# A change to a kernel

A Trainium2 kernel in raw Bass for eight cores. Each change is traced through the code before it is run; then its result is given, and at the end why.

## The inputs

From the reference program:

~~~python
kernel_name = 'mk_seq_preln_d1_jaxref_1024_38ab86'
~~~

The reference program's inputs, by name, type and shape, before any split over the cores:

~~~text
L0_attn_x: float32 [4, 4096, 1024]
L0_attn_log_A: float32 [1024, 64]
L0_attn_B_param: float32 [1024, 64]
L0_attn_C_param: float32 [1024, 64]
L0_attn_D_param: float32 [1024]
L0_attn_log_dt: float32 [1024]
L0_attn_ln_gamma: float32 [1024]
L0_attn_ln_beta: float32 [1024]
L0_attn_W_out: float32 [1024, 1024]
L0_attn_b_out: float32 [1024]
L0_ffn_gate_w: float32 [16, 1024]
L0_ffn_gate_b: float32 [16]
L0_ffn_We1: float32 [16, 1024, 512]
L0_ffn_be1: float32 [16, 512]
L0_ffn_We2: float32 [16, 512, 1024]
L0_ffn_be2: float32 [16, 1024]
L0_ffn_We3: float32 [16, 1024, 512]
L0_ffn_be3: float32 [16, 512]
L0_ffn_ws1: float32 [1024, 1024]
L0_ffn_bs1: float32 [1024]
L0_ffn_ws2: float32 [1024, 1024]
L0_ffn_bs2: float32 [1024]
L0_ffn_ws3: float32 [1024, 1024]
L0_ffn_bs3: float32 [1024]
~~~

## The kernel

This version passes the check below. Parts that the changes do not touch are left out, as marked.

~~~python
import numpy as np
from contextlib import ExitStack
import concourse.bass as bass
import concourse.mybir as mybir
from concourse.bass_utils import run_bass_kernel_spmd
F32 = mybir.dt.float32
I32 = mybir.dt.int32
AF = mybir.ActivationFunctionType
ALU = mybir.AluOpType
AXX = mybir.AxisListType.X
D, N, Q, TOK = 1024, 64, 128, 2048
NT = TOK // 128
NB = 64
EPS = 1e-5
NE, IC = 16, 512
NSLOT = 40
NRUN = 27
NID = 96
W1C, W2C = 9216, 5120
SKIP = 4096.0
E2S = 132
S_SUM, S_SQ, S_MU, S_V1, S_S, S_NB, S_Q1, S_MR = 0, 32, 64, 96, 128, 160, 192, 208
S_SUM3, S_SQ3, S_MU3, S_R33 = 224, 240, 256, 272
S_T0, S_T1, S_T2 = 288, 320, 352
LNB = ((0, 2), (2, 6), (6, 12), (12, 20), (20, 28), (28, 32))
RT_OR, RT_SC, RT_T, RT_S1, RT_S2, RT_SEL = 0, 256, 512, 768, 1024, 1280
RT_MX, RT_SM, RT_RS, RT_GS, RT_RK, RT_GT = 1536, 1552, 1568, 1584, 1648, 1712
RT_PT, RT_CA, RT_CB = 1792, 2304, 2688
RT_NBK, RT_IA, RT_IB, RT_BASE, RT_PF = 3072, 3088, 3120, 3152, 3168
RT_EID, RT_EQ, RT_CM, RT_C48 = 0, 128, 3296, 3200
NCONST = 14
BASE = 16512
class Seq:
    def __init__(self, sem):
        self.sem = sem
        self.n = 0
    def up(self):
        self.n += 1
        return self.sem
def sorted_id(j):
    return (j % 3) * NRUN + j // 3
def build_nc():
    nc = bass.Bass("TRN2", target_bir_lowering=False)
    def ain(name, shape):
        return nc.dram_tensor(name, shape, F32, kind="ExternalInput").ap()
    def internal(name, shape):
        return nc.dram_tensor(name, shape, F32, kind="Internal").ap()
# ... lines 48 to 53 left out
    wc1a = ain("wc1a", [NE * 128, 4096]); wc1b = ain("wc1b", [NE * 128, W1C - 4096]); wc2 = ain("wc2", [NE * 128, W2C])
    ws1 = ain("ws1", [D, D]); ws2 = ain("ws2", [D, D]); ws3 = ain("ws3", [D, D])
    eye = ain("eye", [128, 128]); mk = ain("mk", [128, 128])
    io = ain("io", [128, E2S]);
# ... lines 58 to 64 left out
    out = nc.dram_tensor("out", [TOK, D], F32, kind="ExternalOutput").ap()
    lad = internal("lad", [128, 512])
    ytd = internal("ytd", [D, TOK])
    xb1d = internal("xb1d", [TOK, D])
    xfd = internal("xfd", [TOK, D])
    partd = internal("partd", [TOK, D])
    xt3d = internal("xt3d", [128, 4096])
    xsd = internal("xsd", [NSLOT * 128, D])
    ysd = internal("ysd", [NSLOT * 128, D])
    with ExitStack() as stack:
        def at(name, off, cols, dt=F32):
            return nc.alloc_sbuf_tensor_at(name, [128, cols], dt, offset=BASE + 4 * off)
        def sem(name):
            return stack.enter_context(nc.semaphore(name))
        U = at("U", 0, 32768)
        GAM = at("GAM", 36864, 1024); BET = at("BET", 37888, 1024); JNK = at("JNK", 38912, 1024)
        GW = at("GW", 39936, 1024)
        P1A = at("P1A", 40960, 512); P1T = at("P1T", 41472, 512); P1B = at("P1B", 41984, 512)
        P1C = at("P1C", 42496, 512); P2A = at("P2A", 43008, 512); P2T = at("P2T", 43520, 512)
        MB = [at("MB%d" % i, 32768 + 3072 * i, 3072) for i in range(2)]
        E2 = [at("E2%d" % i, 38912 + 1056 * i, 1056) for i in range(2)]
        GP = [at("GP%d" % i, 41024 + 1024 * i, 1024) for i in range(4)]
        LAB = [at("LAB%d" % i, 45120 + 1024 * i, 1024) for i in range(2)]
        SEV = at("SEV", 47168, 256); STT = at("STT", 47424, 256)
        CF = [at("CF%d" % i, 47680 + 256 * i, 256) for i in range(2)]
        HB = [at("HB%d" % i, 48192 + 264 * i, 264) for i in range(2)]
        YST = [at("YST%d" % i, 48720 + 512 * i, 512) for i in range(2)]
        LA = at("LA", 49744, 512); CB = at("CB", 50256, 512); A128 = at("A128", 50768, 512)
        MK = at("MK", 51280, 128); IO = at("IO", 51408, E2S)
        JB = at("JB", 51576, 1); FLC = at("FLC", 51584, 1)
        KE = at("KE", 51592, 128); KGB = at("KGB", 51720, NE); bcol = at("bcol", 51736, 32)
        gwT = at("gwT", 51768, 256); STA = at("STA", 52024, 416); LTS = at("LTS", 52440, 128)
        ONE = at("ONE", 52568, 128); I48 = at("I48", 52712, 48)
        ERV = at("ERV", 52760, 16); PCL = at("PCL", 52776, 1); IDX = at("IDX", 51280, NID, I32); K32 = at("K32", 51544, 32)
        POS = at("POS", 52832, 32, I32); WTS = at("WTS", 52864, 32); DCL = at("DCL", 52896, 8)
        ZB = at("ZB", 52904, 256)
        XT = [at("XT%d" % i, 16384 + 4096 * i, 4096) for i in range(4)]
        XF = [at("XF%d" % i, 40960 + 1024 * i, 1024) for i in range(2)]
        XB1 = [at("XB1%d" % i, 43008 + 1024 * i, 1024) for i in range(2)]
        XL = [at("XL%d" % i, 45056 + 1024 * i, 1024) for i in range(3)]
        BO = at("BO", 48128, 1024); BS2 = at("BS2", 49152, 1024)
        WS1 = at("WS1", 32768, 8192); WS3 = [at("WS3%d" % i, 4096 * i, 4096) for i in range(2)]
        WS2 = at("WS2", 8192, 8192)
        HTS = at("HTS", 41984, 4096); SIL = at("SIL", 46080, 1024); ZST = at("ZST", 47104, 2048)
        XFB = at("XFB", 49152, 2048); RT = at("RT", 47104, 4096); LG = at("LG", 50432, 512)
        X1 = [at("X1a", 16384, W1C), at("X1b", 32768, W1C), at("X1c", 5120, W1C)]
        X2 = [at("X2a", 25600, W2C), at("X2b", 0, W2C), at("X2c", 41984, W2C)]
        XTE = at("XTE", 30720, 1024)
        XS = [at("XS0", 31744, 1024), at("XS1", 49152, 1024)]
        YB = [at("YB0", 50176, 1024), at("YB1", 47104, 1024)]
        T1E = at("T1E", 48128, 512); SLE = at("SLE", 48640, 512)
        HE = at("HE", 14336, 512); HTE = at("HTE", 14848, 512)
        XT3 = at("XT3", 5120, 4096)
        V1 = [at("V1a", 20480, 4096), at("V1b", 9216, 4096)]
        V3 = [at("V3a", 32768, 4096), at("V3b", 16384, 4096)]
        V2 = [at("V2a", 25600, 4096), at("V2b", 41984, 4096)]
        H2 = at("H2", 36864, 4096); SIL2 = at("SIL2", 48128, 1024)
        G1 = [at("G1a", 0, 1024), at("G1b", 1024, 1024), at("G1c", 2048, 1024)]
        G2 = [at("G2a", 3072, 1024), at("G2b", 4096, 1024), at("G2c", 40960, 1024)]
        PT = [at("PTa", 15360, 1024), at("PTb", 30720, 1024), at("PTc", 31744, 1024)]
        ACC = [at("ACC0", 13312, 1024), at("ACC1", 46080, 1024), at("ACC2", 29696, 1024),
               at("ACC3", 24576, 1024)]
        OST = [at("OST0", 47104, 1024), at("OST1", 50176, 1024)]
        PS = [stack.enter_context(nc.psum_tensor("ps%d" % i, [128, 512], F32))
              for i in range(4)]
        PY = [stack.enter_context(nc.psum_tensor("py%d" % i, [128, 1024], F32))
              for i in range(2)]
        def bank(i):
            return PS[i][:, :] if i < 4 else PY[(i - 4) // 2][:, (i % 2) * 512:(i % 2) * 512 + 512]
        ld_const = sem("ld_const"); ld_p1 = sem("ld_p1"); ld_gam = sem("ld_gam")
        ld_x = [sem("ld_x%d" % i) for i in range(len(LNB))]
        st_lad = sem("st_lad"); ld_lab = [sem("ld_lab%d" % i) for i in range(2)]
        st_y = [sem("st_y%d" % i) for i in range(2)]; st_zero = sem("st_zero")
# ... lines 138 to 149 left out
        ld_e2 = [sem("ld_e2%d" % i) for i in range(3)]
        ld_xs = [sem("ld_xs%d" % i) for i in range(2)]
        st_ys = [sem("st_ys%d" % i) for i in range(2)]
        ld_v13 = [sem("ld_v13a"), sem("ld_v13b")]; ld_v2 = [sem("ld_v2a"), sem("ld_v2b")]
        ld_g = [sem("ld_g%d" % i) for i in range(3)]
        ld_pt = [sem("ld_pt%d" % i) for i in range(3)]
# ... lines 156 to 176 left out
        t_xe = sem("t_xe"); s_xe = sem("s_xe"); t_l1 = sem("t_l1"); v_t1 = sem("v_t1")
        s_sl = sem("s_sl"); v_t3 = sem("v_t3"); v_he = sem("v_he"); t_he = sem("t_he")
        s_he = sem("s_he"); t_l2 = sem("t_l2"); v_ye = sem("v_ye")
        v_ga = sem("v_ga"); v_cb = sem("v_cb")
# ... lines 181 to 183 left out
        def x_src(j):
            src = xo if j < NT else xg
            return src[(j % NT) * 128:(j % NT + 1) * 128, :]
        def u_tile(j):
            c = NT + j if j < NT else j - NT
            return U[:, c * 1024:c * 1024 + 1024]
        def batch_of(j):
            return max(k for k in range(len(LNB)) if LNB[k][0] <= j)
        def wot_block(dcc, h):
            o = (dcc * 2 + h) * 1024
            return U[:, o:o + 512]
        def yg_block(tt, dcc):
            return bass.AP(U, dcc * 2048 + 512 + 256 * (tt % 2), [[32768, 128], [1024, 2], [1, 256]])
        def yg_tile(tt, dcc, k):
            o = (dcc * 2 + k // 2) * 1024 + 512 + 256 * (tt % 2) + (k % 2) * 128
            return U[:, o:o + 128]
        def block_rows(ten, j):
            i = sorted_id(j)
            return ten[i * 64:(i + 1) * 64, :]
        def side(i):
            return slice(64 * i, 64 * i + 64)
        def half_buf(ten, j):
            return ten[:, (j % 2) * 1024:(j % 2) * 1024 + 1024]
        def rows(ten, j):
            return ten[j * 128:(j + 1) * 128, :]
        @block.tensor
        def pe_program(t):
            def tr(dst, src, ident, first, last):
                return t.matmul(dst, src, ident, is_transpose=True, start=first, stop=last,
                                skip_group_check=True)
# ... lines 214 to 218 left out
            def kernels(b):
# ... lines 220 to 222 left out
                for g in range(4):
                    for nh in range(2):
                        k = 2 * g + nh
                        for q in range(4):
                            r = slice(32 * q, 32 * q + 32)
                            past = E2[b % 2][r, k * E2S:k * E2S + 128]
                            ins = t.matmul(PS[q][:, g * 128:g * 128 + 128], past,
# ... lines 230 to 246 left out
            def across(b):
                t.wait_ge(v_sc, b + 1)
                for g in range(4):
                    for nh in range(2):
                        k = 2 * g + nh
                        o = (g // 2) * 512 + (g % 2) * 192
                        for q in range(4):
                            r = slice(32 * q, 32 * q + 32)
                            ins = t.matmul(PY[b % 2][r, o:o + 128],
                                           HB[b % 2][r, 7 + k * 32:39 + k * 32],
# ... lines 257 to 271 left out
            def by_features(j):
                t.wait_ge(v_xf, j + 1)
                if j > 0:
                    t.wait_ge(s_xt, j)
                for hb in range(2):
                    for k in range(4):
                        o = (hb * 4 + k) * 128
                        ins = tr(bank(6 + hb)[:, k * 128:(k + 1) * 128], XF[j % 2][:, o:o + 128], KE[:, :],
                                 k == 0, k == 3)
                ins.then_inc(t_xt, 1)
            def direct(tt, dcc):
                n = tt * 8 + dcc
                if n >= 2:
                    t.wait_ge(v_yd, n - 1)
                for k in range(4):
                    o = (NT + tt * 4 + k) * 1024 + dcc * 128
                    ins = tr(bank(4 + n % 2)[:, k * 128:(k + 1) * 128], U[:, o:o + 128], KE[:, :],
                             k == 0, k == 3)
                ins.then_inc(t_ut, 1)
# ... lines 291 to 309 left out
            def up1(u):
                g, ic = u // 8, u % 8
                for dcc in range(8):
                    w0 = dcc * 1024 + ic * 128
                    t.matmul(PS[u % 2][:, :], WS1[:, w0:w0 + 128], XT[g][:, dcc * 512:dcc * 512 + 512],
                             start=dcc == 0, stop=dcc == 7, skip_group_check=True)
            def up3(u):
                g, ic = u // 8, u % 8
                for dcc in range(8):
                    w3 = dcc * 512 + (ic % 4) * 128
                    ins = t.matmul(PS[2 + u % 2][:, :], WS3[ic // 4][:, w3:w3 + 128],
                                   XT[g][:, dcc * 512:dcc * 512 + 512], start=dcc == 0,
                                   stop=dcc == 7, skip_group_check=True)
                ins.then_inc(t_hs, 1)
# ... lines 324 to 373 left out
                            ins = t.matmul(bank(4 + 2 * (n % 2) + h),
                                           HTS[:, ic * 512 + k * 128:ic * 512 + k * 128 + 128],
                                           WS2[:, ic * 1024 + h * 512:ic * 1024 + h * 512 + 512],
                                           start=ic == 0, stop=ic == 7, skip_group_check=True)
                    ins.then_inc(t_zs, 1)
            def rows_by_features(s):
                t.wait_ge(ld_xs[s % 2], 32 * (s // 2 + 1))
                if s == 0:
                    t.wait_ge(v_hs, 24)
                else:
                    t.wait_ge(s_xe, 2 * s)
                for hb in range(2):
                    for k in range(4):
                        o = hb * 512 + k * 128
                        ins = tr(PS[hb][:, k * 128:(k + 1) * 128], XS[s % 2][:, o:o + 128], KE[:, :],
                                 k == 0, k == 3)
                    ins.then_inc(t_xe, 1)
            def second(s):
                t.wait_ge(s_he, s + 1)
                if s == 0:
                    t.wait_ge(v_zs, 12)
                else:
                    t.wait_ge(v_ye, s)
                for i in range(2):
                    t.wait_ge(ld_e2[(2 * s + i) % 3], 16 * ((2 * s + i) // 3 + 1))
                for ic in range(4):
                    for h in range(2):
                        o = ic * 1024 + h * 512
                        for i in range(2):
                            ins = t.matmul(bank(5 + h)[side(i), :], HTE[:, ic * 128 + 64 * i:ic * 128 + 64 * i + 64],
                                           X2[(2 * s + i) % 3][:, o:o + 512], start=ic == 0, stop=ic == 3,
                                           tile_position=(0, 64 * i), skip_group_check=True)
                ins.then_inc(t_l2, 1)
            rows_by_features(0)
            for s in range(NSLOT):
                if s > 0:
                    t.wait_ge(v_he, s)
                for c in range(8):
                    if c % 4 == 0:
                        for i in range(2):
                            t.wait_ge((ld_e1a, ld_e1b)[c // 4][(2 * s + i) % 3], 16 * ((2 * s + i) // 3 + 1))
                        t.wait_ge(s_xe, 2 * s + c // 4 + 1)
                    for h in range(2):
                        o = (c // 4) * 4096 + h * 2048 + (c % 4) * 512
                        for i in range(2):
                            ins = t.matmul(PS[2 + h][side(i), :], XTE[:, c * 128 + 64 * i:c * 128 + 64 * i + 64],
                                           X1[(2 * s + i) % 3][:, o:o + 512], start=c == 0, stop=c == 7,
                                           tile_position=(0, 64 * i), skip_group_check=True)
                    if c == 3:
                        ins.then_inc(t_l1a, 1)
                ins.then_inc(t_l1, 1)
                if s + 1 < NSLOT:
                    rows_by_features(s + 1)
                if s > 0:
                    second(s - 1)
                else:
                    t.wait_ge(v_zs, 12)
                t.wait_ge(v_he, s + 1)
                for k in range(4):
                    ins = tr(bank(4)[:, k * 128:(k + 1) * 128], HE[:, k * 128:(k + 1) * 128], KE[:, :],
                             k == 0, k == 3)
                ins.then_inc(t_he, 1)
            second(NSLOT - 1)
            t.wait_ge(s_xe, 2 * NSLOT)
            for u in range(8):
                hf, ic4 = 1 - u // 4, u % 4
                if u % 4 == 0:
                    t.wait_ge(ld_v13[hf], 48 if hf == 1 else 32)
                if u >= 2:
                    t.wait_ge(v_h2, u - 1)
                for dcc in range(8):
                    w0 = dcc * 512 + ic4 * 128
                    mov = XT3[:, dcc * 512:dcc * 512 + 512]
                    t.matmul(PS[u % 2][:, :], V1[hf][:, w0:w0 + 128], mov, start=dcc == 0,
                             stop=dcc == 7, skip_group_check=True)
                    ins = t.matmul(PS[2 + u % 2][:, :], V3[hf][:, w0:w0 + 128], mov, start=dcc == 0,
                                   stop=dcc == 7, skip_group_check=True)
                ins.then_inc(t_h2, 1)
            t.wait_ge(ld_v2[0], 16)
            t.wait_ge(ld_v2[1], 16)
            t.wait_ge(v_ye, NSLOT)
            for k in range(4):
                if k >= 2:
# ... lines 457 to 469 left out
        def act_program(s):
            for k in range(len(LNB)):
                a, e = LNB[k]
                s.wait_ge(ld_x[k], 16 * (e - a))
# ... lines 474 to 490 left out
            def decays(b):
                s.wait_ge(p_ar, b + 1)
                s.activation(E2[b % 2][:, :], E2[b % 2][:, :], AF.Exp).then_inc(s_e2, 1)
            def entries(b):
                s.wait_ge(ld_lab[b % 2], 16 * (b // 2 + 1))
                if b >= 2:
                    s.wait_ge(t_it, b - 1)
                s.activation(bass.AP(MB[b % 2], 128, [[3072, 128], [192, 16], [1, 64]]), LAB[b % 2][:, :],
                             AF.Exp, scale=JB[:, 0:1]).then_inc(s_bt, 1)
            def outputs(b):
                s.wait_ge(t_in, b + 1)
                if b >= 2:
                    s.wait_ge(st_y[b % 2], 64 * (b // 2))
                s.copy(YST[b % 2][:, :], bass.AP(PY[b % 2], 0, [[1024, 128], [512, 2], [192, 2], [1, 128]])
                       ).then_inc(s_y, 1)
            def carries(b):
                if b >= 2:
                    s.wait_ge(v_sc, b - 1)
                s.copy(bass.AP(CF[b % 2], 1, [[256, 128], [32, 8], [1, 31]]),
                       bass.AP(A128, b * 8, [[512, 128], [1, 8], [0, 31]])).then_inc(s_cf, 1)
# ... lines 511 to 536 left out
                def features(j):
                    s.wait_ge(t_xt, j + 1)
                    for hb in range(2):
                        o = hb * 2048 + (j % 4) * 128
                        ins = s.copy(bass.AP(XT[j // 4], o, [[4096, 128], [512, 4], [1, 128]]), bank(6 + hb))
                    ins.then_inc(s_xt, 1)
# ... lines 543 to 559 left out
            for u in range(24):
                ic = u % 8
                s.wait_ge(t_hs, u + 1)
                if u >= 2:
                    s.wait_ge(v_hs, u - 1)
                else:
                    s.wait_ge(p_xb, NT)
                s.activation(SIL[:, (u % 2) * 512:(u % 2) * 512 + 512], PS[u % 2][:, :], AF.Silu,
# ... lines 568 to 571 left out
            def rows_out(s_):
                for hb in range(2):
                    s.wait_ge(t_xe, 2 * s_ + hb + 1)
                    s.copy(XTE[:, hb * 512:hb * 512 + 512], PS[hb][:, :]).then_inc(s_xe, 1)
            rows_out(0)
            for n in range(NSLOT):
                s.wait_ge(v_t1, n + 1)
                if n > 0:
                    s.wait_ge(v_he, n)
                s.activation(SLE[:, :], T1E[:, :], AF.Silu).then_inc(s_sl, 1)
                if n + 1 < NSLOT:
                    rows_out(n + 1)
                s.wait_ge(t_he, n + 1)
                s.copy(HTE[:, :], bank(4)).then_inc(s_he, 1)
            for u in range(8):
# ... lines 587 to 590 left out
                else:
                    s.wait_ge(v_he, NSLOT)
                c = 8 + hf * 4 + ic4
                s.activation(SIL2[:, (u % 2) * 512:(u % 2) * 512 + 512], PS[u % 2][:, :], AF.Silu,
                             bias=bcol[:, c:c + 1], scale=1.0).then_inc(s_h2, 1)
        @block.vector
        def dve_program(v):
            seq = Seq(v_seq)
            def done(ins):
                ins.then_inc(seq.up(), 1)
                v.wait_ge(v_seq, seq.n)
            def st(c0, k):
                return STA[:, c0 + LNB[k][0]:c0 + LNB[k][1]]
            def variances(k):
                v.wait_ge(s_stat, 2 * LNB[k][1])
                v.tensor_scalar_mul(st(S_MU, k), st(S_SUM, k), 1.0 / D).then_inc(seq.up(), 1)
                done(v.scalar_tensor_tensor(st(S_T0, k), st(S_SUM, k), 1.0 / D / D, st(S_SUM, k), ALU.mult, ALU.mult))
                done(v.scalar_tensor_tensor(st(S_V1, k), st(S_SQ, k), 1.0 / D, st(S_T0, k), ALU.mult,
                                            ALU.subtract))
                done(v.tensor_scalar(st(S_T0, k), st(S_V1, k), 1.0 + EPS, EPS * EPS, ALU.mult, ALU.add))
                v.reciprocal(st(S_T1, k), st(S_T0, k)).then_inc(v_rin, 1)
            def factors(k):
                v.wait_ge(s_rt, k + 1)
                done(v.tensor_tensor(st(S_T1, k), st(S_S, k), st(S_S, k), ALU.mult))
                done(v.tensor_tensor(st(S_T1, k), st(S_T0, k), st(S_T1, k), ALU.mult))
                done(v.tensor_scalar(st(S_T1, k), st(S_T1, k), -0.5, 1.5, ALU.mult, ALU.add))
                done(v.tensor_tensor(st(S_S, k), st(S_S, k), st(S_T1, k), ALU.mult))
            def applied(k):
                for j in range(LNB[k][0], LNB[k][1]):
                    v.scalar_tensor_tensor(u_tile(j), u_tile(j), STA[:, S_MU + j:S_MU + j + 1], GAM[:, :],
                                           ALU.subtract, ALU.mult).then_inc(v_gm, 1)
                for j in range(LNB[k][0], LNB[k][1]):
                    v.wait_ge(v_gm, j + 1)
                    v.scalar_tensor_tensor(u_tile(j), u_tile(j), STA[:, S_S + j:S_S + j + 1], BET[:, :],
                                           ALU.mult, ALU.add).then_inc(u_ok, 1)
            def gate_weights():
                v.memset(gwT[:, :], 0.0).then_inc(seq.up(), 1)
                for i in range(2):
                    v.memset(CF[i][:, :], 0.0).then_inc(v_cf, 1)
                    v.memset(HB[i][:, 0:8], 0.0).then_inc(v_hb, 1)
                v.wait_ge(v_seq, seq.n)
                v.wait_ge(t_gw, 1)
                v.tensor_copy(bass.AP(gwT, 0, [[256, 128], [32, 8], [1, 16]]),
                              bass.AP(PS[2], 0, [[512, 128], [16, 8], [1, 16]])).then_inc(v_gw, 1)
            def parameters():
                v.wait_ge(s_exp, 2)
                v.scalar_tensor_tensor(P2A[:, :], P2A[:, :], -1.0, P2T[:, :], ALU.mult,
                                       ALU.mult).then_inc(v_la2, 1)
                v.tensor_tensor(CB[:, :], P1B[:, :], P1C[:, :], ALU.mult).then_inc(seq.up(), 1)
                v.wait_ge(s_exp, 4)
                v.scalar_tensor_tensor(LA[:, :], P1A[:, :], -1.0, P1T[:, :], ALU.mult, ALU.mult).then_inc(v_la, 1)
                v.wait_ge(v_seq, seq.n)
                v.tensor_tensor(CB[:, :], CB[:, :], P1T[:, :], ALU.mult).then_inc(v_cb0, 1)
                v.wait_ge(v_la, 1)
                v.tensor_scalar_mul(A128[:, :], LA[:, :], 128.0).then_inc(v_la, 1)
# ... lines 646 to 655 left out
            def q16(c0):
                return STA[:, c0:c0 + 16]
# ... lines 658 to 668 left out
            def masked(b):
                for q in range(4):
                    v.wait_ge(t_m, b + 1)
                    if b >= 2:
                        v.wait_ge(t_it, b - 1)
                    elif b == 1:
                        v.wait_ge(u_ok, 2 * NT)
                    v.tensor_tensor(bass.AP(MB[b % 2], q * 192, [[3072, 128], [768, 4], [1, 128]]),
                                    bass.AP(PS[q], 0, [[512, 128], [128, 4], [1, 128]]),
                                    bass.AP(MK, 0, [[128, 128], [0, 4], [1, 128]]), ALU.mult).then_inc(v_m, 1)
# ... lines 679 to 694 left out
            def direct(tt, dcc):
                n = tt * 8 + dcc
                v.wait_ge(t_ut, n + 1)
                if tt > 0:
                    v.wait_ge(ld_yg[tt % 2], 16 * (8 * (tt // 2 + 1) - (tt + 1) % 2))
                elif dcc == 0:
                    v.wait_ge(ld_yg[0], 16 * 7)
                elif dcc == 7:
                    v.wait_ge(ld_y7, 16)
                v.scalar_tensor_tensor(yg_block(tt, dcc), bass.AP(PY[0], (n % 2) * 512, [[1024, 128], [256, 2], [1, 256]]),
                                       DCL[:, dcc:dcc + 1], yg_block(tt, dcc),
                                       ALU.mult, ALU.add).then_inc(v_yd, 1)
            for dcc in range(8):
                direct(0, dcc)
            for ti in range(NT):
# ... lines 710 to 712 left out
                def st(c0):
                    return STA[:, c0 + ti:c0 + ti + 1]
                def done(ins):
                    ins.then_inc(seq.up(), 1)
                    v.wait_ge(v_seq, seq.n)
# ... lines 718 to 720 left out
                for h in range(2):
                    c = slice(h * 512, h * 512 + 512)
                    ins = v.tensor_tensor(xl[:, c], PS[2 * (ti % 2) + h][:, :], xl[:, c], ALU.add)
                ins.then_inc(v_x1, 1)
# ... lines 725 to 737 left out
            def ra(o, dims):
                return bass.AP(RT, o, [[4096, 128]] + dims)
            def over_e(o):
                return ra(o, [[1, 16], [0, 16]])
            def all_e(o):
                return ra(o, [[16, 16], [1, 16]])
            def done(ins):
                ins.then_inc(seq.up(), 1)
                v.wait_ge(v_seq, seq.n)
            def gated(u):
                g, ic = u // 8, u % 8
                v.wait_ge(s_hs, u + 1)
                if u == 0:
                    v.wait_ge(t_xt, NT)
                    for b2 in range(2):
                        v.wait_ge(st_xf[b2], 128)
                        v.wait_ge(st_xb[b2], 128)
                elif ic == 0:
                    v.wait_ge(t_zs, 4 * g)
# ... lines 757 to 775 left out
            def member(i):
                return ra(RT_SC + i, [[16, 16], [4, 4]])
            for n, (i, k) in enumerate([(0, 1), (0, 2), (0, 3), (1, 2), (1, 3), (2, 3)]):
                done(v.tensor_tensor(ra(RT_GT if n else RT_GS, [[4, 16], [1, 4]]), member(i), member(k),
                                     ALU.add))
                if n:
# ... lines 782 to 807 left out
            def places():
# ... lines 809 to 835 left out
                for c, upto in ((0, a), (48, RT_C48)):
                    done(v.tensor_tensor(ra(RT_CM, blk), ra(upto, [[0, 48], [1, 16]]),
                                         bass.AP(I48, 0, [[48, 128], [1, 48], [0, 16]]), ALU.is_le))
                    done(v.tensor_reduce(ra(RT_EID + c, [[1, 48]]), ra(RT_CM, blk), axis=AXX, op=ALU.add))
                done(v.tensor_scalar_min(ra(RT_EID, all_id), ra(RT_EID, all_id), 15.0))
                done(v.memset(ra(RT_EQ, all_id), 0.0))
                for k in range(3):
                    o, n = NRUN * k, [[1, NRUN - 1]]
                    done(v.tensor_tensor(ra(RT_EQ + o + 1, n), ra(RT_EID + o + 1, n), ra(RT_EID + o, n),
                                         ALU.is_equal))
                done(v.tensor_scalar_mul(ra(RT_EQ, all_id), ra(RT_EQ, all_id), SKIP))
                done(v.tensor_scalar(ra(RT_EID, all_id), ra(RT_EID, all_id), 128.0, PCL[:, 0:1],
                                     ALU.mult, ALU.add))
                done(v.tensor_tensor(ra(RT_EID, all_id), ra(RT_EID, all_id), ra(RT_EQ, all_id), ALU.add))
# ... lines 850 to 866 left out
            def rows_out(s):
                v.wait_ge(t_l2, s + 1)
                if s >= 2:
                    v.wait_ge(st_ys[s % 2], 32 * (s // 2))
                y = YB[s % 2]
                for h in range(2):
                    c = slice(h * 512, h * 512 + 512)
                    for i in range(2):
                        ins = v.tensor_tensor(y[side(i), c], bank(5 + h)[side(i), :],
                                              X2[(2 * s + i) % 3][side(i), 4096 + h * 512:4608 + h * 512], ALU.add)
                ins.then_inc(v_ye, 1)
            for b2 in range(2):
                v.wait_ge(st_pt[b2], 96)
                v.wait_ge(st_sc[b2], 256)
            for s in range(NSLOT):
                v.wait_ge(t_l1, s + 1)
                for i in range(2):
                    ins = v.tensor_tensor(T1E[side(i), :], PS[2][side(i), :],
                                          X1[(2 * s + i) % 3][side(i), 8192:8704], ALU.add)
                ins.then_inc(v_t1, 1)
                if s > 0:
                    v.wait_ge(t_he, s)
                for i in range(2):
                    ins = v.tensor_tensor(HE[side(i), :], PS[3][side(i), :],
                                          X1[(2 * s + i) % 3][side(i), 8704:9216], ALU.add)
                ins.then_inc(v_t3, 1)
                v.wait_ge(v_t3, s + 1)
                v.wait_ge(s_sl, s + 1)
                v.tensor_tensor(HE[:, :], HE[:, :], SLE[:, :], ALU.mult).then_inc(v_he, 1)
                if s > 0:
                    rows_out(s - 1)
            rows_out(NSLOT - 1)
            def summed(i):
                acc = PT[i % 3] if i < 12 else ACC[i - 12]
                v.wait_ge(ld_g[i % 3], 32 * (i // 3 + 1))
                if i < 12:
                    v.wait_ge(ld_pt[i % 3], 16 * (i // 3 + 1))
                else:
                    v.wait_ge(ld_acc, 64)
                v.scalar_tensor_tensor(acc[:, :], G1[i % 3][:, :], WTS[:, i:i + 1], acc[:, :],
                                       ALU.mult, ALU.add).then_inc(v_ga, 1)
                v.wait_ge(v_ga, i + 1)
                v.scalar_tensor_tensor(acc[:, :], G2[i % 3][:, :], WTS[:, 16 + i:17 + i], acc[:, :],
                                       ALU.mult, ALU.add).then_inc(v_cb, 1)
# ... lines 911 to 917 left out
                if u >= 1:
                    summed(2 * u - 2)
                    summed(2 * u - 1)
            summed(14)
            summed(15)
            for b2 in range(2):
                v.wait_ge(st_ys[b2], 16 * NSLOT)
            v.wait_ge(v_cb, NT)
            for k in range(4):
                v.wait_ge(t_z2, k + 1)
                if k >= 2:
                    v.wait_ge(st_f[k % 2], 16)
                b = 4 + 2 * (k % 2)
# ... lines 931 to 934 left out
        def pool_program(g):
# ... lines 936 to 943 left out
            def exponents(b):
                if b >= 2:
                    g.wait_ge(t_m, b - 1)
                    g.wait_ge(p_gp, b - 1)
                g.tensor_tensor(bass.AP(E2[b % 2], 0, [[1056, 128], [E2S, 8], [1, E2S]]),
                                bass.AP(LA, b * 8, [[512, 128], [1, 8], [0, E2S]]),
                                bass.AP(IO, 0, [[E2S, 128], [0, 8], [1, E2S]]), ALU.mult).then_inc(p_ar, 1)
# ... lines 951 to 967 left out
            def with_bias(j):
                g.wait_ge(v_x1, j + 1)
                if j >= 2:
                    g.wait_ge(st_xb[j % 2], 16 * (j // 2))
                g.tensor_tensor(XB1[j % 2][:, :], XL[j % 3][:, :], BS2[:, :], ALU.add).then_inc(p_xb, 1)
# ... lines 973 to 984 left out
            g.wait_ge(v_pos, 1)
            for b2 in range(2):
                g.wait_ge(st_xf[b2], 128)
            g.wait_ge(st_zero, 16 * NSLOT)
            for j in range(NT):
                if j == 0:
# ... lines 991 to 1001 left out
            def gathered(dst, src, j, landing):
                i = sorted_id(j)
                g.indirect_dma_start(dst, None, src, bass.IndirectOffsetOnAxis(ap=IDX[:, i:i + 1], axis=0),
                                     bounds_check=last_row, oob_is_err=False).then_inc(landing[j % 3], 16)
            def layer1a(j):
                gathered(X1[j % 3][:, 0:4096], wc1a, j, ld_e1a)
            def layer1b(j):
                gathered(X1[j % 3][:, 4096:W1C], wc1b, j, ld_e1b)
            def layer2(j):
                gathered(X2[j % 3][:, :], wc2, j, ld_e2)
            g.wait_ge(t_hs, 24)
# ... lines 1013 to 1016 left out
            for j in range(2):
                layer2(j)
            g.wait_ge(t_zs, 12)
            layer1a(2)
            layer1b(2)
            layer2(2)
            for s in range(NSLOT):
                later = [j for j in (2 * s + 3, 2 * s + 4) if j < 2 * NSLOT]
                if later:
                    g.wait_ge(t_l1a, s + 1)
                for j in later:
                    layer1a(j)
                if later:
                    g.wait_ge(v_he, s + 1)
                for j in later:
                    layer1b(j)
                if s > 0:
                    g.wait_ge(v_ye, s)
                    layer2(2 * s + 1)
                    if 2 * s + 2 < 2 * NSLOT:
                        layer2(2 * s + 2)
            for b2 in range(2):
                g.wait_ge(st_ys[b2], 16 * NSLOT)
            g.wait_ge(v_he, NSLOT)
            for i in range(NT):
                if i >= 3:
                    g.wait_ge(v_cb, i - 2)
                for buf, c in ((G1, 0), (G2, 16)):
                    g.indirect_dma_start(buf[i % 3][:, :], None, ysd,
                                         bass.IndirectOffsetOnAxis(ap=POS[:, c + i:c + i + 1], axis=0)
                                         ).then_inc(ld_g[i % 3], 16)
        @block.sync
        def sp_program(y):
# ... lines 1050 to 1056 left out
            def steps(b):
                if b >= 2:
                    y.wait_ge(s_bt, b - 1)
                y.dma_start(out=LAB[b % 2][:, :], in_=bass.AP(lad.tensor, b * 1024, [[0, 128], [1, 1024]])
                            ).then_inc(ld_lab[b % 2], 16)
            def weights(ten, src):
                return (bass.AP(ten, 0, [[8192, 128], [1024, 8], [1, 1024]]),
                        bass.AP(src.tensor, 0, [[D, 128], [128 * D, 8], [1, D]]))
            def outputs(b):
                y.wait_ge(s_y, b + 1)
                for q in range(4):
                    y.dma_start(out=bass.AP(ytd.tensor, (b * 16 + q) * TOK, [[128, 16], [4 * TOK, 4], [1, 128]]),
                                in_=bass.AP(YST[b % 2], (32 * q + 16) * 512, [[512, 16], [128, 4], [1, 128]])
                                ).then_inc(st_y[b % 2], 16)
            def by_rows(tt, dcc, landing):
                y.dma_start(out=yg_block(tt, dcc),
                            in_=bass.AP(ytd.tensor, dcc * 128 * TOK + tt * 512, [[TOK, 128], [256, 2], [1, 256]])
                            ).then_inc(landing, 16)
# ... lines 1075 to 1077 left out
            for b in range(NB):
# ... lines 1079 to 1087 left out
                if b >= 57:
                    for b2 in range(2):
                        y.wait_ge(st_y[b2], 64 * 4 * (b - 56))
                    y.wait_ge(t_it, 48)
                    by_rows(0, b - 57, ld_yg[0])
            outputs(NB - 1)
            def halves(ten, src, hf):
                return (bass.AP(ten, 0, [[4096, 128], [512, 8], [1, 512]]),
                        bass.AP(src.tensor, hf * 512, [[D, 128], [128 * D, 8], [1, 512]]))
            for b2 in range(2):
                y.wait_ge(st_y[b2], 64 * (NB // 2))
            by_rows(0, 7, ld_y7)
            y.wait_ge(p_zb, 1)
# ... lines 1101 to 1108 left out
            for ti in range(NT):
# ... lines 1110 to 1113 left out
                if ti == NT - 1:
                    y.wait_ge(t_w, NT)
                    o, i = halves(WS3[0], ws3, 0)
                    y.dma_start(out=o, in_=i).then_inc(ld_ws3[0], 16)
                y.wait_ge(v_xf, ti + 1)
                y.dma_start(out=rows(xfd, ti), in_=XF[ti % 2][:, :]).then_inc(st_xf[ti % 2], 16)
                for k in range(3 * ti, min(3 * ti + 3, NSLOT)):
                    y.dma_start(out=rows(xsd, k), in_=bass.AP(ZB, 0, [[256, 128], [0, 4], [1, 256]])
                                ).then_inc(st_zero, 16)
                y.wait_ge(p_xb, ti + 1)
                y.dma_start(out=rows(xb1d, ti), in_=XB1[ti % 2][:, :]).then_inc(st_xb[ti % 2], 16)
                if ti + 3 < NT:
                    y.dma_start(out=XL[ti % 3][:, :], in_=x_src(ti + 3)).then_inc(ld_xl[ti % 3], 16)
            o, i = halves(WS3[1], ws3, 1)
            y.dma_start(out=o, in_=i).then_inc(ld_ws3[1], 16)
            o, i = weights(WS2, ws2)
# ... lines 1130 to 1132 left out
            y.wait_ge(v_pos, 1)
            for b2 in range(2):
                y.wait_ge(st_xb[b2], 128)
            for n in range(12):
                if n >= 2:
                    y.wait_ge(st_pt[n % 2], 16 * (n // 2))
                y.dma_start(out=half_buf(ZST, n), in_=rows(xb1d, n)).then_inc(ld_xb[n % 2], 16)
                if n == 8:
                    for b2 in range(2):
                        y.wait_ge(st_sc[b2], 256)
                    y.wait_ge(st_xt3, 16)
                    for j in range(4):
                        y.dma_start(out=XS[j // 2][side(j % 2), :], in_=block_rows(xsd, j)).then_inc(ld_xs[j // 2], 16)
                if n >= 1:
                    y.wait_ge(v_zs, n)
                    y.dma_start(out=rows(partd, n - 1), in_=half_buf(ZST, n - 1)).then_inc(st_pt[(n - 1) % 2], 16)
            y.wait_ge(v_zs, 12)
            y.dma_start(out=rows(partd, 11), in_=half_buf(ZST, 11)).then_inc(st_pt[1], 16)
            def down(hf):
                return (bass.AP(V2[hf], 0, [[4096, 128], [1024, 4], [1, 1024]]),
                        bass.AP(ws2.tensor, hf * 512 * D, [[D, 128], [128 * D, 4], [1, D]]))
            def stored(s):
                for i in range(2):
                    y.dma_start(out=block_rows(ysd, 2 * s + i), in_=YB[s % 2][side(i), :]).then_inc(st_ys[s % 2], 16)
            for s in range(NSLOT):
                y.wait_ge(t_xe, 2 * s + 2)
                if s + 2 < NSLOT:
                    for i in range(2):
                        y.dma_start(out=XS[s % 2][side(i), :], in_=block_rows(xsd, 2 * s + 4 + i)
                                    ).then_inc(ld_xs[s % 2], 16)
                if s == NSLOT - 1:
                    y.wait_ge(v_he, NSLOT - 1)
                    y.wait_ge(st_xt3, 16)
                    y.dma_start(out=XT3[:, :], in_=xt3d).then_inc(ld_v13[1], 16)
                    o, i = halves(V1[1], ws1, 1)
                    y.dma_start(out=o, in_=i).then_inc(ld_v13[1], 16)
                if s >= 1:
                    y.wait_ge(v_ye, s)
                    stored(s - 1)
            y.wait_ge(v_he, NSLOT)
            o, i = halves(V3[1], ws3, 1)
            y.dma_start(out=o, in_=i).then_inc(ld_v13[1], 16)
            o, i = down(1)
            y.dma_start(out=o, in_=i).then_inc(ld_v2[1], 16)
            o, i = halves(V1[0], ws1, 0)
            y.dma_start(out=o, in_=i).then_inc(ld_v13[0], 16)
            o, i = halves(V3[0], ws3, 0)
            y.dma_start(out=o, in_=i).then_inc(ld_v13[0], 16)
            y.wait_ge(v_ye, NSLOT)
            stored(NSLOT - 1)
            o, i = down(0)
            y.dma_start(out=o, in_=i).then_inc(ld_v2[0], 16)
            for k in range(4):
                y.dma_start(out=ACC[k][:, :], in_=rows(xb1d, 12 + k)).then_inc(ld_acc, 16)
            y.wait_ge(t_xe, 2 * NSLOT)
            y.wait_ge(t_l1, NSLOT)
            for i in range(14):
                if i < 12:
# ... lines 1191 to 1199 left out
            for b3 in range(3):
                y.wait_ge(st_o[b3], 64)
            for b2 in range(2):
                y.wait_ge(st_f[b2], 32)
    return nc
def _consts():
    def row(a):
        return np.tile(np.asarray(a, np.float32)[None, :], (128, 1))
    return {"eye": np.eye(128, dtype=np.float32), "mk": np.tril(np.ones((128, 128), np.float32)),
            "io": row(np.arange(E2S) - 64.0),
            "jb": (64.0 + np.arange(128, dtype=np.float32))[:, None].copy(),
            "lts": np.triu(np.ones((128, 128), np.float32), 1), "k32": row(64.0 * np.arange(32)),
            "i48": row(np.arange(48)), "erv": row(16.0 - np.arange(16)),
            "pcl": np.arange(128, dtype=np.float32)[:, None].copy()}
def _last_first(a):
    return np.ascontiguousarray(a.reshape(NT, 128, D)[:, ::-1, :]).reshape(TOK, D)
def _by_quads(a):
    return np.ascontiguousarray(a.reshape(256, 4, 2, 32).transpose(1, 3, 0, 2).reshape(128, 512))
def _expert_rows(i):
    w1 = i["L0_ffn_We1"].reshape(16, 8, 128, 512).transpose(0, 2, 1, 3).reshape(16, 128, 4096)
    w3 = i["L0_ffn_We3"].reshape(16, 8, 128, 512).transpose(0, 2, 1, 3).reshape(16, 128, 4096)
    w2 = i["L0_ffn_We2"].reshape(16, 4, 128, 1024).transpose(0, 2, 1, 3).reshape(16, 128, 4096)
    def every(b):
        return np.broadcast_to(b[:, None, :], (16, 128, b.shape[1]))
    a = np.concatenate([w1[:, :, :2048], w3[:, :, :2048]], 2)
    b = np.concatenate([w1[:, :, 2048:], w3[:, :, 2048:], every(i["L0_ffn_be1"]), every(i["L0_ffn_be3"])], 2)
    c = np.concatenate([w2, every(i["L0_ffn_be2"])], 2)
    return [np.ascontiguousarray(m.reshape(2048, -1)) for m in (a, b, c)]
def _bcolh(i):
    o = np.zeros((128, 32), np.float32)
    o[:, 8:16] = i["L0_ffn_bs1"].reshape(8, 128).T
    o[:, 16:24] = i["L0_ffn_bs3"].reshape(8, 128).T
    return o
_NC_CACHE = {}
def make_in_maps(i):
# ... lines 1235 to 1237 left out
    dt = np.tile(i["L0_attn_log_dt"][:, None], (1, N))
    def every(a):
        return np.tile(a[None, :], (128, 1))
    base = {
# ... lines 1242 to 1245 left out
        "wc1a": wc1a, "wc1b": wc1b, "wc2": wc2,
        "ws1": i["L0_ffn_ws1"], "ws2": i["L0_ffn_ws2"], "ws3": i["L0_ffn_ws3"],
        "gamb": every(i["L0_attn_ln_gamma"]), "betb": every(i["L0_attn_ln_beta"]),
        "bcolh": _bcolh(i), "dcolh": i["L0_attn_D_param"].reshape(8, 128).T.copy(),
# ... lines 1250 to 1264 left out
def kernel(**inputs):
    i = {k: np.ascontiguousarray(np.asarray(vv, np.float32)) for k, vv in inputs.items()}
    if "nc" not in _NC_CACHE:
        _NC_CACHE["nc"] = build_nc()
    nc = _NC_CACHE["nc"]
    in_maps = make_in_maps(i)
    res = run_bass_kernel_spmd(nc, in_maps, core_ids=list(range(8)))
    outp = np.empty((4, 4096, D), np.float32)
    for k in range(8):
        b, h = k // 2, k % 2
        outp[b, h * TOK:(h + 1) * TOK, :] = _last_first(np.asarray(res.results[k]["out"]))
    return outp
~~~

## The check

Each version is built for the chip and then run in the instruction-level simulator with its race detector on. The run must end, and the outputs must be finite and agree with the reference within bounds. A version can fail by a data race, a semaphore race, a deadlock, NaN or inf, wrong values, a read of memory that it has not written, or a refusal by the build. The simulator fills memory that was never written with NaN and refuses most reads of bytes that still belong to an earlier tile.

## Change 1, to the kernel above

~~~diff
--- before.py
+++ after.py
@@ -14,7 +14,8 @@
 EPS = 1e-5
 NE, IC = 16, 512
 NSLOT = 40
-NRUN = 27
+NBLK = 79
+RUN = ((0, 27), (27, 26), (53, 26))
 NID = 96
 W1C, W2C = 9216, 5120
 SKIP = 4096.0
@@ -38,7 +39,7 @@
         self.n += 1
         return self.sem
 def sorted_id(j):
-    return (j % 3) * NRUN + j // 3
+    return RUN[j % 3][0] + j // 3
 def build_nc():
     nc = bass.Bass("TRN2", target_bir_lowering=False)
     def ain(name, shape):
@@ -70,7 +71,7 @@
     partd = internal("partd", [TOK, D])
     xt3d = internal("xt3d", [128, 4096])
     xsd = internal("xsd", [NSLOT * 128, D])
-    ysd = internal("ysd", [NSLOT * 128, D])
+    ysd = internal("ysd", [NBLK * 64, D])
     with ExitStack() as stack:
         def at(name, off, cols, dt=F32):
             return nc.alloc_sbuf_tensor_at(name, [128, cols], dt, offset=BASE + 4 * off)
@@ -116,7 +117,7 @@
         HE = at("HE", 14336, 512); HTE = at("HTE", 14848, 512)
         XT3 = at("XT3", 5120, 4096)
         V1 = [at("V1a", 20480, 4096), at("V1b", 9216, 4096)]
-        V3 = [at("V3a", 32768, 4096), at("V3b", 16384, 4096)]
+        V3 = [at("V3a", 16384, 4096), at("V3b", 32768, 4096)]
         V2 = [at("V2a", 25600, 4096), at("V2b", 41984, 4096)]
         H2 = at("H2", 36864, 4096); SIL2 = at("SIL2", 48128, 1024)
         G1 = [at("G1a", 0, 1024), at("G1b", 1024, 1024), at("G1c", 2048, 1024)]
@@ -200,6 +201,8 @@
         def block_rows(ten, j):
             i = sorted_id(j)
             return ten[i * 64:(i + 1) * 64, :]
+        def sides(s):
+            return range(2) if 2 * s + 1 < NBLK else range(1)
         def side(i):
             return slice(64 * i, 64 * i + 64)
         def half_buf(ten, j):
@@ -377,7 +380,7 @@
                                            start=ic == 0, stop=ic == 7, skip_group_check=True)
                     ins.then_inc(t_zs, 1)
             def rows_by_features(s):
-                t.wait_ge(ld_xs[s % 2], 32 * (s // 2 + 1))
+                t.wait_ge(ld_xs[s % 2], 32 * (s // 2) + 16 * len(sides(s)))
                 if s == 0:
                     t.wait_ge(v_hs, 24)
                 else:
@@ -394,12 +397,12 @@
                     t.wait_ge(v_zs, 12)
                 else:
                     t.wait_ge(v_ye, s)
-                for i in range(2):
+                for i in sides(s):
                     t.wait_ge(ld_e2[(2 * s + i) % 3], 16 * ((2 * s + i) // 3 + 1))
                 for ic in range(4):
                     for h in range(2):
                         o = ic * 1024 + h * 512
-                        for i in range(2):
+                        for i in sides(s):
                             ins = t.matmul(bank(5 + h)[side(i), :], HTE[:, ic * 128 + 64 * i:ic * 128 + 64 * i + 64],
                                            X2[(2 * s + i) % 3][:, o:o + 512], start=ic == 0, stop=ic == 3,
                                            tile_position=(0, 64 * i), skip_group_check=True)
@@ -410,12 +413,12 @@
                     t.wait_ge(v_he, s)
                 for c in range(8):
                     if c % 4 == 0:
-                        for i in range(2):
+                        for i in sides(s):
                             t.wait_ge((ld_e1a, ld_e1b)[c // 4][(2 * s + i) % 3], 16 * ((2 * s + i) // 3 + 1))
                         t.wait_ge(s_xe, 2 * s + c // 4 + 1)
                     for h in range(2):
                         o = (c // 4) * 4096 + h * 2048 + (c % 4) * 512
-                        for i in range(2):
+                        for i in sides(s):
                             ins = t.matmul(PS[2 + h][side(i), :], XTE[:, c * 128 + 64 * i:c * 128 + 64 * i + 64],
                                            X1[(2 * s + i) % 3][:, o:o + 512], start=c == 0, stop=c == 7,
                                            tile_position=(0, 64 * i), skip_group_check=True)
@@ -839,8 +842,8 @@
                     done(v.tensor_reduce(ra(RT_EID + c, [[1, 48]]), ra(RT_CM, blk), axis=AXX, op=ALU.add))
                 done(v.tensor_scalar_min(ra(RT_EID, all_id), ra(RT_EID, all_id), 15.0))
                 done(v.memset(ra(RT_EQ, all_id), 0.0))
-                for k in range(3):
-                    o, n = NRUN * k, [[1, NRUN - 1]]
+                for o, length in RUN:
+                    n = [[1, length - 1]]
                     done(v.tensor_tensor(ra(RT_EQ + o + 1, n), ra(RT_EID + o + 1, n), ra(RT_EID + o, n),
                                          ALU.is_equal))
                 done(v.tensor_scalar_mul(ra(RT_EQ, all_id), ra(RT_EQ, all_id), SKIP))
@@ -871,7 +874,7 @@
                 y = YB[s % 2]
                 for h in range(2):
                     c = slice(h * 512, h * 512 + 512)
-                    for i in range(2):
+                    for i in sides(s):
                         ins = v.tensor_tensor(y[side(i), c], bank(5 + h)[side(i), :],
                                               X2[(2 * s + i) % 3][side(i), 4096 + h * 512:4608 + h * 512], ALU.add)
                 ins.then_inc(v_ye, 1)
@@ -880,19 +883,20 @@
                 v.wait_ge(st_sc[b2], 256)
             for s in range(NSLOT):
                 v.wait_ge(t_l1, s + 1)
-                for i in range(2):
+                for i in sides(s):
                     ins = v.tensor_tensor(T1E[side(i), :], PS[2][side(i), :],
                                           X1[(2 * s + i) % 3][side(i), 8192:8704], ALU.add)
                 ins.then_inc(v_t1, 1)
                 if s > 0:
                     v.wait_ge(t_he, s)
-                for i in range(2):
+                for i in sides(s):
                     ins = v.tensor_tensor(HE[side(i), :], PS[3][side(i), :],
                                           X1[(2 * s + i) % 3][side(i), 8704:9216], ALU.add)
                 ins.then_inc(v_t3, 1)
                 v.wait_ge(v_t3, s + 1)
                 v.wait_ge(s_sl, s + 1)
-                v.tensor_tensor(HE[:, :], HE[:, :], SLE[:, :], ALU.mult).then_inc(v_he, 1)
+                r = slice(0, 64 * len(sides(s)))
+                v.tensor_tensor(HE[r, :], HE[r, :], SLE[r, :], ALU.mult).then_inc(v_he, 1)
                 if s > 0:
                     rows_out(s - 1)
             rows_out(NSLOT - 1)
@@ -921,7 +925,7 @@
             summed(14)
             summed(15)
             for b2 in range(2):
-                v.wait_ge(st_ys[b2], 16 * NSLOT)
+                v.wait_ge(st_ys[b2], 16 * NSLOT - 16 * b2)
             v.wait_ge(v_cb, NT)
             for k in range(4):
                 v.wait_ge(t_z2, k + 1)
@@ -1021,7 +1025,7 @@
             layer1b(2)
             layer2(2)
             for s in range(NSLOT):
-                later = [j for j in (2 * s + 3, 2 * s + 4) if j < 2 * NSLOT]
+                later = [j for j in (2 * s + 3, 2 * s + 4) if j < NBLK]
                 if later:
                     g.wait_ge(t_l1a, s + 1)
                 for j in later:
@@ -1032,11 +1036,11 @@
                     layer1b(j)
                 if s > 0:
                     g.wait_ge(v_ye, s)
-                    layer2(2 * s + 1)
-                    if 2 * s + 2 < 2 * NSLOT:
-                        layer2(2 * s + 2)
+                    for j in (2 * s + 1, 2 * s + 2):
+                        if j < NBLK:
+                            layer2(j)
             for b2 in range(2):
-                g.wait_ge(st_ys[b2], 16 * NSLOT)
+                g.wait_ge(st_ys[b2], 16 * NSLOT - 16 * b2)
             g.wait_ge(v_he, NSLOT)
             for i in range(NT):
                 if i >= 3:
@@ -1152,12 +1156,12 @@
                 return (bass.AP(V2[hf], 0, [[4096, 128], [1024, 4], [1, 1024]]),
                         bass.AP(ws2.tensor, hf * 512 * D, [[D, 128], [128 * D, 4], [1, D]]))
             def stored(s):
-                for i in range(2):
+                for i in sides(s):
                     y.dma_start(out=block_rows(ysd, 2 * s + i), in_=YB[s % 2][side(i), :]).then_inc(st_ys[s % 2], 16)
             for s in range(NSLOT):
                 y.wait_ge(t_xe, 2 * s + 2)
                 if s + 2 < NSLOT:
-                    for i in range(2):
+                    for i in sides(s + 2):
                         y.dma_start(out=XS[s % 2][side(i), :], in_=block_rows(xsd, 2 * s + 4 + i)
                                     ).then_inc(ld_xs[s % 2], 16)
                 if s == NSLOT - 1:
@@ -1166,14 +1170,14 @@
                     y.dma_start(out=XT3[:, :], in_=xt3d).then_inc(ld_v13[1], 16)
                     o, i = halves(V1[1], ws1, 1)
                     y.dma_start(out=o, in_=i).then_inc(ld_v13[1], 16)
+                    o, i = halves(V3[1], ws3, 1)
+                    y.dma_start(out=o, in_=i).then_inc(ld_v13[1], 16)
                 if s >= 1:
                     y.wait_ge(v_ye, s)
                     stored(s - 1)
-            y.wait_ge(v_he, NSLOT)
-            o, i = halves(V3[1], ws3, 1)
-            y.dma_start(out=o, in_=i).then_inc(ld_v13[1], 16)
             o, i = down(1)
             y.dma_start(out=o, in_=i).then_inc(ld_v2[1], 16)
+            y.wait_ge(v_he, NSLOT)
             o, i = halves(V1[0], ws1, 0)
             y.dma_start(out=o, in_=i).then_inc(ld_v13[0], 16)
             o, i = halves(V3[0], ws3, 0)
~~~

### Trace

1. The hunks in order.
   - Constants: `NRUN` goes, `NBLK = 79` and `RUN` arrive.
   - `sorted_id` uses `RUN`.
   - `ysd` shrinks from 5120 to 79*64 = 5056 rows.
   - `V3` swaps its offsets: hf 0 at 16384, hf 1 at 32768.
   - `sides(s)` is new: one side for s = 39, else two.
   - PE: the `ld_xs` count, and the `ld_e1*`/`ld_e2` waits and matmuls per side.
   - DVE: the `RT_EQ` runs, `rows_out`, `T1E`, `HE` and the product by side, and the `st_ys` wait.
   - Pool: gathers bounded by `NBLK`, and the `st_ys` wait.
   - SP: `stored` and the `XS` loads per side, `V3[1]` moved into s = 39, `y.wait_ge(v_he, NSLOT)` moved behind `down(1)`.

2. Are 79 blocks enough? `places` is partly left out. The zero fill, two `POS` groups of 16 tiles and 64-row blocks indicate 2048*2 = 4096 assignments over 16 experts. The sum of ceil(n/64) is at most (4096 + 16*63)/64 = 79.75, so 79. The eightieth block could never hold a row, and no `POS` value of a valid placement reaches row 5056.

3. Is `sorted_id` a bijection on 0..78? j%3 = 0 gives j = 0..78, 27 values, ids 0..26. j%3 = 1 gives j = 1..76, 26 values, ids 27..52. j%3 = 2 gives j = 2..77, ids 53..78. j = 79 would give 27+26 = 53, a collision with j = 2. Its uses are `block_rows` and `gathered`. The SP load is bounded by `sides(s + 2)`, the store by `sides(s)`, Pool by `j < NBLK`; the initial `XS` loads use j = 0..3. No j = 79 remains.

4. Does the skip flag still match the rings? `RT_EQ` for (0,27) is set at ids 1..26, for (27,26) at 28..52, for (53,26) at 54..78. The first id of each run stays 0, so each ring's first gather is a real load. Consecutive ids in a run are j and j+3, which share `X1[j % 3]`, so a skipped row keeps the right expert's weights. The memset covers all 96 ids first and each step is followed by a `v_seq` wait. Whether unseen lines of `places` name `NRUN` or use the old loop's `k` cannot be read from the page; no printed line does.

5. Counts of `ld_xs`. Slot 39 uses `XS[1]`: slots 1, 3, ..., 37 give 19*32 = 608, slot 39 adds 16, total 624. The wait is 32*19 + 16 = 624. Slot 38: 32*19 + 32 = 640 on `ld_xs[0]`, 20 slots of 32. A middle slot, 20: 32*10+32 = 352, eleven even slots. Could a mixture of loads meet 624 early? The slot-39 load waits for `t_xe` 76, which follows PE's wait for slot 37, so the 608 has landed.

6. Does slot 39 read unwritten bytes? `rows_by_features(39)` transposes all 128 rows of `XS[1]`; rows 64..127 hold slot 37's data, finite. `T1E` rows 64..127 hold slot 38's values, read whole by ACT's Silu. `HE` rows 64..127 hold slot 38's product, read whole by the transpose, then `HTE` in full. `second(39)` uses only columns `ic*128` to `ic*128+64` of `HTE`, that is rows 0..63 of `HE`. PSUM rows 64..127 of PS[2], PS[3] and banks 5, 6 are not read by DVE at slot 39. The stale rows never reach a result.

7. `ins` with one side: the last matmul has i = 0, h = 1, and `t_l1a`, `t_l1`, `t_l2` attach to it. The Trainium skill's PSUM page says matmuls finish in program order, so the earlier h = 0 is covered. Its `start` clears bits over the two written quadrants only. DVE operands all begin at partition 0, so the input quadrants agree.

8. Counts of `st_ys`. Even: 20*32 = 640 = 16*40. Odd: 19*32 + 16 = 624 = 640 − 16. The DVE and Pool waits `16 * NSLOT - 16 * b2` match. `rows_out(39)` waits for 32*19 = 608 on side 1, stores of slots 1..37. Every ysd block 0..78 is stored once, so the final gather from `ysd` has no hole.

9. Pool's tail. s = 37: `later` = 77, 78, after `t_l1a` 38 and `v_he` 38; their rings were last used by j = 74 and 75, both slot 37. s = 38: `later` is empty, and `layer2(77)`, `layer2(78)` follow `v_ye` 38, which covers j = 74 and 75 in X2. s = 39: no gather. PE waits for j = 78 at 16*27 = 432 on ring 0, with 27 gathers for j = 0, 3, ..., 78. No wait expects a gather that is gone.

10. Early `V3[1]`. Its new bytes, words 32768..36863, lie in `X1b` (32768..41983), ring 1. The last ring-1 block is j = 76, in slot 38, since j = 79 is gone. The load is behind `y.wait_ge(v_he, NSLOT - 1)`, that is 39, the product of slot 38, which DVE issues after `t_l1` 39. PE had waited for the gathers of j = 76 before those matmuls. Slot 39 reads `X1a` only. Had `V3b` stayed at 16384 it would have hit `X1a` in use; the swap moves it away. `XT3` and `V1b` lie in `X1c`, whose last block is j = 77, also slot 38.

11. `V3[0]`, now words 16384..20479, and `V1[0]`, 20480..24575, lie in `X1a`, read by slot 39 through j = 78. Both loads come after `y.wait_ge(v_he, NSLOT)`, which follows `t_l1` 40 and the bias reads.

12. `down(1)` loses the v_he 40 wait in front. It writes 41984..46079, inside `X2c` (41984..47103), ring 2, last block j = 77. Who reads it last? `second(38)` and `rows_out(38)`. In the SP loop's s = 39 trip `y.wait_ge(v_ye, s)` needs 39, which DVE signals after waiting `t_l2` 39. Slot 39 uses `X2a`. DVE also places v_he 40 before `rows_out(38)`, so little is lost. That wait orders the load.

13. `ld_v13[1]` receives XT3, V1[1], V3[1]: 48, and PE waits 48 at u = 0; `ld_v13[0]` gets 32 and is waited at 32 at u = 4. Both are full totals, so completion order among the DMAs does not matter. Does the earlier issue create a cycle? SP at s = 39 waits for `t_xe` 80 and `v_he` 39; slot 38 of DVE needs `st_ys` 608 at most, from stores up to slot 37, issued in the s = 38 trip. None depends on what SP has yet to issue. Then v_he 40 needs slot 39's loads, issued in the s = 37 trip.

14. Later tenants of the swapped space: `H2` begins at 36864, `ACC3` at 24576, neither overlapping either `V3`; `G2c` at 40960 is behind Pool's `v_he` 40. The DVE lines for H2 and the output are partly left out, but use no `V3` bytes by the printed map.

15. Weighing: every altered count equals its increments, and the dropped block is one no assignment can fill. The riskiest new access is the early `V3[1]` load into `X1b`, closed by `y.wait_ge(v_he, NSLOT - 1)` together with the missing j = 79. No fault was reached, so the forecast is a pass, with a small reserve for unseen lines of `places`.

Verdict before the run: it passes the check (chance of passing: 94 in 100).

### Result

The version passed the check. It also gave the right result on a Trainium2 chip.

## Why change 1 passed

A near version deadlocked:

~~~text
DeadlockException: Deadlock detected!
simulate(): machine quiescent with 5 timeline(s) still parked — deadlock:
  Core 0: PE is stuck at I-9854 (EventSemaphore, just before kernel.py:422): ld_e1a1 (Sem141) is 416 and must be >= 432. Everything found on this core that adds to it has run; PL I-15609 (DMACopy, kernel.py:1008) is the last in program order.
  Core 0: DVE is stuck at I-14509 (EventSemaphore, just before kernel.py:887): t_l1 (Sem231) is 39 and must be >= 40. PE I-9874 (Matmult, kernel.py:422) would add 1, but comes 20 instructions after I-9854, where PE is stuck.
[cut]
~~~

From that version to this one:

~~~diff
--- before.py
+++ after.py
@@ -72,5 +72,5 @@
     xt3d = internal("xt3d", [128, 4096])
     xsd = internal("xsd", [NSLOT * 128, D])
-    ysd = internal("ysd", [NSLOT * 128, D])
+    ysd = internal("ysd", [NBLK * 64, D])
     with ExitStack() as stack:
         def at(name, off, cols, dt=F32):
@@ -398,5 +398,5 @@
                 else:
                     t.wait_ge(v_ye, s)
-                for i in range(2):
+                for i in sides(s):
                     t.wait_ge(ld_e2[(2 * s + i) % 3], 16 * ((2 * s + i) // 3 + 1))
                 for ic in range(4):
@@ -414,5 +414,5 @@
                 for c in range(8):
                     if c % 4 == 0:
-                        for i in range(2):
+                        for i in sides(s):
                             t.wait_ge((ld_e1a, ld_e1b)[c // 4][(2 * s + i) % 3], 16 * ((2 * s + i) // 3 + 1))
                         t.wait_ge(s_xe, 2 * s + c // 4 + 1)
~~~

`NBLK = 79` drops block j = 79, so Pool's `if j < NBLK` leaves ring 1 (79 % 3 = 1) with 26 gathers, j = 1, 4, ..., 76. That totals 26*16 = 416 on each ring-1 landing semaphore. The change breaks most easily if a consumer still waits for the dropped gather.

At s = 39, `for i in sides(s)` before the `ld_e1a`/`ld_e1b` wait yields only i = 0: j = 78, ring 0, needing 16*27 = 432 from 27 gathers. The count is met.

The near version kept `for i in range(2)` there. Its i = 1 asked ring 1 for 16*(79//3 + 1) = 432, and the message shows exactly that: `ld_e1a1` "is 416 and must be >= 432", with everything found that adds to it already run. DVE then waits for `t_l1` 40, which PE would only add after the stuck wait.

The `ld_e2` wait in `second` had the same fault, 416 against 432, but PE never reached it (not run). The old kernel was protected because its `2 * NSLOT` = 80 blocks included j = 79.

The deciding rule comes from the code and is confirmed by the message: a wait's threshold must not exceed the increments that are really issued.

The trace in hindsight. The forecast was right. Step 9 decided it: "No wait expects a gather that is gone". Its 432 on ring 0 against 27 gathers recounts correctly, and the near version failed on precisely that point.

Step 13 is false in a detail: "from stores up to slot 37, issued in the s = 38 trip". `rows_out(38)` waits 608 on `st_ys[0]`, which is 19 even slots, 0 to 36; the last is stored in the s = 37 trip. Its finding of no cycle stands.

Step 4 left open whether unseen lines of `places` use the removed names, and step 2 took the placement bound partly from left-out lines; the pass settles both for the tested input.

To carry over. When a last block is dropped from a producer loop with ring semaphores, recompute for each consumer wait in the final trip its ring index and threshold, and compare them with the increments that ring still receives.
